# A change to a kernel

A Trainium2 kernel in raw Bass. Each change is traced through the code before it is run; then its result is given, and at the end why.

## The inputs

From the reference program:

~~~python
kernel_name = 'mk_gnn_preln_d1_gnn_r8_3a1a56'
_drawn_inputs = setup_inputs
def setup_inputs(seed: int=0):
    np.random.seed(seed)
    _w = jnp.asarray
    def _rec_inputs():
        import jax
        import jax.numpy as jnp
        _gk = jax.random.key(seed)
        x = -0.0009044 + 1 * jax.random.normal(jax.random.fold_in(_gk, 1), (12500, 32), jnp.float32)
        src = jax.random.randint(jax.random.fold_in(_gk, 2), (400000,), 0, 12500, jnp.int32)
        dst = jax.random.randint(jax.random.fold_in(_gk, 3), (400000,), 0, 12500, jnp.int32)
        _o = jnp.argsort(dst, stable=True)
        src = src[_o]
        dst = dst[_o]
        edge_attr_32 = 0.000196303 + 1.00016 * jax.random.normal(jax.random.fold_in(_gk, 11), (400000, 32), jnp.float32)
        return (x, src, dst, edge_attr_32)
    x, src, dst, edge_attr_32 = _rec_inputs()
    def _L0_gnn_setup():
        import jax, jax.numpy as jnp
        import numpy as np
        N_NODES = 6250
        N_EDGES = 100000
        X_DIM = 32
        E_DIM = 32
        HID = 64
        OUT = 32
        key = jax.random.key(seed)
        ks = jax.random.split(key, 6)
        x = jax.random.normal(ks[0], (N_NODES, X_DIM), dtype=jnp.float32)
        edge_index = jax.random.randint(ks[1], (2, N_EDGES), 0, N_NODES, dtype=jnp.int64)
        edge_attr = jax.random.normal(ks[2], (N_EDGES, E_DIM), dtype=jnp.float32)
        in_dim = 2 * X_DIM + E_DIM
        W1 = jax.random.normal(ks[3], (in_dim, HID), dtype=jnp.float32) * (1.0 / np.sqrt(in_dim))
        b1 = jnp.zeros((HID,), dtype=jnp.float32)
        W2 = jax.random.normal(ks[4], (HID, OUT), dtype=jnp.float32) * (1.0 / np.sqrt(HID))
        b2 = jnp.zeros((OUT,), dtype=jnp.float32)
        return {'x': x, 'edge_index': edge_index, 'edge_attr': edge_attr, 'W1': W1, 'b1': b1, 'W2': W2, 'b2': b2}
    _L0_gnn_all = _L0_gnn_setup()
    _L0_gnn_in = {k: v for k, v in _L0_gnn_all.items() if k in ('W1', 'b1', 'W2', 'b2')}
    del _L0_gnn_all
    return {'x': x, 'src': src, 'dst': dst, 'edge_attr_32': edge_attr_32, 'L0_gnn_W1': _L0_gnn_in['W1'], 'L0_gnn_b1': _L0_gnn_in['b1'], 'L0_gnn_W2': _L0_gnn_in['W2'], 'L0_gnn_b2': _L0_gnn_in['b2']}
def setup_inputs(seed=0):
    import zlib
    import numpy as np
    out = dict(_drawn_inputs(seed))
    spreads = {'L0_gnn_b1': (0.0, 0.1), 'L0_gnn_b2': (0.0, 0.1)}
    factors = {}
    for name, (base, spread) in spreads.items():
        noise = np.random.default_rng([zlib.crc32(name.encode()), seed]).standard_normal(out[name].shape)
        drawn = base * np.exp(spread * noise) if base else spread * noise
        out[name] = jnp.asarray(drawn.astype(out[name].dtype))
    for name, factor in factors.items():
        out[name] = (out[name] * factor).astype(out[name].dtype)
    return out
~~~

## The kernel

This version passes the check below. Parts that the changes do not touch are left out, as marked.

~~~python
from contextlib import ExitStack
import concourse.bass as bass
from concourse import mybir
F32, BF16, I32, U32 = mybir.dt.float32, mybir.dt.bfloat16, mybir.dt.int32, mybir.dt.uint32
ALU = mybir.AluOpType
ACT = mybir.ActivationFunctionType
AX_X = mybir.AxisListType.X
N, E, F, HID = 12500, 400000, 32, 64
EPS = 1e-5
P = 128
A = 4
R = 4
BLK = P * R
G = -(-E // (A * BLK))
while (E - G * BLK) % (A - 1):
    G += 1
LEN = G * BLK
S = (E - LEN) // (A - 1)
assert 0 < S <= LEN and (A - 1) * S + LEN == E
PN, NJ = 125, 100
assert PN * NJ == N
EP = E // PN
SEARCH = 640
BLOCKS = E // SEARCH
assert BLOCKS * SEARCH == E
HB = 5
NHB = NJ // HB
SLOTS = 4
PEEL = SLOTS + 1
assert (G - PEEL) % SLOTS == 0
TG = 32
NT = -(-G // TG)
ZCOL = 2000
ZDMAS = E * F // (P * ZCOL)
assert ZDMAS * P * ZCOL == E * F
D = 16
def value_or_none(v):
    return None if isinstance(v, int) and v <= 0 else v
def wait(eng, sem, v):
    if value_or_none(v) is not None:
        eng.wait_ge(sem, v)
def over_groups(eng, step):
    for g in range(PEEL):
        step(g, g % SLOTS)
    with eng.Fori(0, (G - PEEL) // SLOTS) as i:
        for k in range(SLOTS):
            step(i * SLOTS + (PEEL + k), (PEEL + k) % SLOTS)
def build(nc, x, src, dst, edge_attr, W1, b1, W2, b2, out):
    ctx = ExitStack()
    with ctx:
        def sb(name, shape, dt=F32):
            return ctx.enter_context(nc.sbuf_tensor(name, shape, dt))
        def bank(name):
            return ctx.enter_context(nc.psum_tensor(name, [P, 512], F32))
        def sem(name):
            return ctx.enter_context(nc.semaphore(name))
        h_dram = nc.dram_tensor("h_dram", [N, F], F32, kind="Internal").ap()
        dst_dram = nc.dram_tensor("dst_dram", [BLOCKS, SEARCH], F32, kind="Internal").ap()
        same_dram = nc.dram_tensor("same_dram", [E], BF16, kind="Internal").ap()
        first_rows = nc.dram_tensor("first_rows", [E + N, F], F32, kind="Internal").ap()
        run_max = nc.dram_tensor("run_max", [A * LEN + 1, F], F32, kind="Internal").ap()
        x_sb = sb("x_sb", [PN, NJ, F])
        h_sb = sb("h_sb", [PN, NJ, F])
        work = sb("work", [PN, 2 * HB * SEARCH])
        centred = work[:, 0:NJ * F].rearrange("p (j f) -> p j f", f=F)
        squared = work[:, NJ * F:2 * NJ * F].rearrange("p (j f) -> p j f", f=F)
        block_rows = work[:, :].rearrange("p (s k e) -> p s k e", s=2, k=HB)
        out_sb = work[:, 0:NJ * F].rearrange("p (j f) -> p j f", f=F)
        mean = sb("mean", [PN, NJ])
        var = sb("var", [PN, NJ])
        std = sb("std", [PN, NJ])
        rstd = sb("rstd", [PN, NJ])
        node_i = sb("node_i", [PN, NJ], I32)
        node = sb("node", [PN, NJ])
        coarse = sb("coarse", [PN, NJ])
        fine = sb("fine", [PN, NJ])
        block = sb("block", [PN, NJ])
        first = sb("first", [PN, NJ])
        nxt = sb("nxt", [PN, NJ])
        empty = sb("empty", [PN, NJ])
        tmp = sb("tmp", [PN, NJ])
        scatter_at = sb("scatter_at", [PN, NJ])
        last = sb("last", [PN, NJ])
        gather_at = sb("gather_at", [PN, NJ])
        junk = sb("junk", [PN, 2, SEARCH])
        ends_i = sb("ends_i", [1, BLOCKS], I32)
        ends_f = sb("ends_f", [1, BLOCKS])
        ends = sb("ends", [PN, BLOCKS])
        search_ix = sb("search_ix", [PN, 2 * HB], U32)
# ... lines 90 to 98 left out
        at_start = sb("at_start", [PN, A - 1, NJ])
        carry = sb("carry", [PN, A - 1, F])
        dst_i = sb("dst_i", [PN, EP], I32)
        dst_f = dst_i[:, :].bitcast(F32)
        before = sb("before", [PN, 1])
        before_i = sb("before_i", [PN, 1], I32)
        same = sb("same", [PN, EP], BF16)
        src_i = sb("src_i", [P, NT, BLK], I32)
        src_f = src_i[:, :, :].bitcast(F32)
        src_ix = sb("src_ix", [P, NT * TG, A, R], U32)
        zeros = sb("zeros", [P, ZCOL])
        ident = sb("ident", [P, P])
        ones = sb("ones", [1, PN])
        spread = sb("spread", [A, A, F], BF16)
# ... lines 113 to 120 left out
        first_at_r = sb("first_at_r", [P, 2, R, A, F])
# ... lines 122 to 124 left out
        ea_t = sb("ea_t", [P, 2, BLK])
        src_t = sb("src_t", [P, 2, BLK])
        dst_t = sb("dst_t", [P, 2, BLK])
        hid = sb("hid", [P, 2, 2, BLK])
        v_t = sb("v_t", [P, 2, BLK])
        max_t = sb("max_t", [P, 2, BLK])
        max_out = sb("max_out", [P, 2, A, R, F])
        ps_same, ps_ea, ps_src, ps_first = bank("ps_same"), bank("ps_ea"), bank("ps_src"), bank("ps_first")
        ps_hid = [bank("ps_hid0"), bank("ps_hid1")]
        ps_v, ps_back = bank("ps_v"), bank("ps_back")
        x_loaded, dst_loaded, ends_loaded, src_loaded = sem("x_loaded"), sem("dst_loaded"), sem("ends_loaded"), sem("src_loaded")
        weights_loaded, starts_loaded = sem("weights_loaded"), sem("starts_loaded")
        h_written, dst_written, same_written, rows_cleared = sem("h_written"), sem("dst_written"), sem("same_written"), sem("rows_cleared")
        zero_row_written, start_rows_read, start_rows_written = sem("zero_row_written"), sem("start_rows_read"), sem("start_rows_written")
        next_shifted = sem("next_shifted")
        zeros_made, consts_made, idents_made, src_padded = sem("zeros_made"), sem("consts_made"), sem("idents_made"), sem("src_padded")
        ln_step, std_made, h_made = sem("ln_step"), sem("std_made"), sem("h_made")
        dst_ready, same_made, ends_ready, ends_bcast, ends_copied = sem("dst_ready"), sem("same_made"), sem("ends_ready"), sem("ends_bcast"), sem("ends_copied")
        src_ready, src_turned, src_placed = sem("src_ready"), sem("src_turned"), sem("src_placed")
        coarse_done, search_staged, fine_done = sem("coarse_done"), sem("search_staged"), sem("fine_done")
        blocks_read = [sem("blocks_read0"), sem("blocks_read1")]
        place_step, first_made = sem("place_step"), sem("first_made")
        scatter_staged = sem("scatter_staged")
# ... lines 148 to 153 left out
        first_ordered, ea_ordered = sem("first_ordered"), sem("ea_ordered")
        same_spread, first_turned, ea_turned, srcs_turned = sem("same_spread"), sem("first_turned"), sem("ea_turned"), sem("srcs_turned")
        same_copied, ea_copied, src_copied, first_placed, dst_filled = sem("same_copied"), sem("ea_copied"), sem("src_copied"), sem("first_placed"), sem("dst_filled")
        hid_summed = [sem("hid_summed0"), sem("hid_summed1")]
# ... lines 158 to 162 left out
        def by_group(t):
            return bass.AP(t.tensor, 0, [[R * F, P], [S * F, A], [BLK * F, G], [1, R * F]])
# ... lines 165 to 167 left out
        max_view = run_max[0:A * LEN, :].rearrange("(a g p r) f -> p a g (r f)", a=A, g=G, p=P)
        dst_flat = dst.rearrange("(p e) -> p e", p=PN)
        block_ = ctx.enter_context(nc.Block())
        @block_.sync
        def _(sp):
            sp.dma_start(x_sb[:, :, :], x.rearrange("(p j) f -> p j f", p=PN)).then_inc(x_loaded, D)
            sp.dma_start(dst_i[:, :], dst_flat).then_inc(dst_loaded, D)
            sp.dma_start(before_i[1:PN, :], dst_flat[0:PN - 1, EP - 1:EP],
                         allow_slow_non_contiguous=True).then_inc(dst_loaded, D)
            sp.dma_start(ends_i[:, :], dst.rearrange("(o b e) -> o b e", o=1, e=SEARCH)[:, :, SEARCH - 1],
                         allow_slow_non_contiguous=True).then_inc(ends_loaded, D)
            sp.wait_ge(src_padded, 1)
            full = G // TG
            for a in range(A):
                sp.dma_start(src_i[a * TG:(a + 1) * TG, 0:full, :],
                             src[a * S:a * S + full * TG * BLK].rearrange("(t g e) -> g t e", g=TG, e=BLK)).then_inc(src_loaded, D)
                sp.dma_start(src_i[a * TG:a * TG + G - full * TG, full, :],
                             src[a * S + full * TG * BLK:a * S + LEN].rearrange("(g e) -> g e", e=BLK)).then_inc(src_loaded, D)
            sp.dma_start(start_ix[:, :], bass.AP(dst.tensor, 0, [[S, A], [1, 1]]).bitcast(U32),
                         allow_slow_non_contiguous=True).then_inc(starts_loaded, D)
            sp.dma_start(start_i[:, :], bass.AP(dst.tensor, S, [[0, PN], [S, A - 1]]),
                         allow_slow_non_contiguous=True).then_inc(starts_loaded, D)
            sp.wait_ge(consts_made, 4)
            for a in range(A):
# ... lines 192 to 195 left out
                sp.dma_start(w2_blk[a * HID:(a + 1) * HID, a, :], W2).then_inc(weights_loaded, D)
                sp.dma_start(b1_col[a * HID:(a + 1) * HID, :], b1.rearrange("(f o) -> f o", o=1)).then_inc(weights_loaded, D)
            sp.wait_ge(h_made, 1)
            sp.dma_start(h_dram.rearrange("(p j) f -> p j f", p=PN), h_sb[:, :, :]).then_inc(h_written, D)
            sp.wait_ge(dst_ready, 2)
            sp.dma_start(dst_dram.rearrange("b e -> (b e)").rearrange("(p e) -> p e", p=PN), dst_f).then_inc(dst_written, D)
            sp.wait_ge(same_made, 3)
            sp.dma_start(same_dram.rearrange("(p e) -> p e", p=PN), same[:, :]).then_inc(same_written, D)
            sp.dma_start(run_max[A * LEN:A * LEN + 1, :], zeros[0:1, 0:F]).then_inc(zero_row_written, D)
            sp.wait_ge(rows_cleared, D * ZDMAS)
            sp.wait_ge(start_rows_read, D)
            sp.dma_start(bass.AP(first_rows.tensor, 0, [[S * F, A], [1, F]]), start_rows[:, :]).then_inc(start_rows_written, D)
            sp.wait_ge(first_made, 3)
            sp.dma_start(nxt[0:PN - 1, NJ - 1:NJ], first[1:PN, 0:1], allow_slow_non_contiguous=True).then_inc(next_shifted, D)
            sp.wait_ge(same_written, D)
            def store(g, par):
                sp.wait_ge(max_copied, g + 1)
                sp.dma_start(max_view[:, :, bass.ds(g, 1), :].rearrange("p a o e -> p (a o) e"),
                             max_out[:, par, :, :, :].rearrange("p a r f -> p a (r f)")).then_inc(max_stored[par], D)
            def step(g, slot):
                wait(sp, ea_ordered, g - SLOTS + 1)
                sp.dma_start(ea_in[:, slot, :, :], ea_view[:, :, bass.ds(g, 1), :].rearrange("p a o e -> p (a o) e")).then_inc(ea_loaded[slot], D)
                wait(sp, same_spread, g - SLOTS + 1)
                sp.dma_start(same_in[:, slot, :], same_view[:, bass.ds(g, 1), :].rearrange("a o e -> a (o e)")).then_inc(same_loaded[slot], D)
                if isinstance(g, int) and g == 0:
                    for s in scattered:
                        sp.wait_ge(s, D * HB * NHB // 2)
                wait(sp, first_ordered, g - SLOTS + 1)
                sp.dma_start(first_in[:, slot, :, :], first_view[:, :, bass.ds(g, 1), :].rearrange("p a o e -> p (a o) e")).then_inc(first_loaded[slot], D)
                if not isinstance(g, int) or g >= PEEL:
                    store(g - PEEL, (slot - PEEL) % 2)
# ... lines 227 to 232 left out
            with sp.Fori(0, NHB // 2) as i:
                sp.wait_ge(final_done, i * 2 + 2)
                cols = bass.ds(i * (2 * HB), 2 * HB)
                sp.dma_start(out.rearrange("(p j) f -> p j f", p=PN)[:, cols, :], out_sb[:, cols, :]).then_inc(out_written, D)
            sp.wait_ge(out_written, D * NHB // 2)
        @block_.gpsimd
        def _(pool):
            pool.memset(zeros[:, :], 0.0).then_inc(zeros_made, 1)
            pool.memset(src_i[:, NT - 1, :], 0).then_inc(src_padded, 1)
            pool.memset(ident[:, :], 0.0).then_inc(consts_made, 1)
            pool.memset(spread[:, :, :], 0.0).then_inc(consts_made, 1)
            pool.memset(w1_blk[:, :, :, :], 0.0).then_inc(consts_made, 1)
            pool.memset(w2_blk[:, :, :], 0.0).then_inc(consts_made, 1)
            pool.memset(ones[:, :], 1.0).then_inc(idents_made, 1)
            pool.memset(before[:, :], -1.0).then_inc(idents_made, 1)
            pool.iota(node_i[:, :], pattern=[[1, NJ]], base=0, channel_multiplier=NJ).then_inc(idents_made, 1)
            pool.wait_ge(consts_made, 4)
            pool.affine_select(out=ident[:, :], in_=ident[:, :], compare_op=ALU.not_equal, fill=1.0,
                               base=0, pattern=[[-1, P]], channel_multiplier=1).then_inc(idents_made, 1)
            pool.affine_select(out=spread[:, :, :], in_=spread[:, :, :], compare_op=ALU.not_equal, fill=1.0,
                               base=0, pattern=[[-1, A], [0, F]], channel_multiplier=1).then_inc(idents_made, 1)
# ... lines 254 to 261 left out
                            in_offset=bass.IndirectOffsetOnAxis(ap=ix_ring[:, slot, a * R + r:a * R + r + 1], axis=0),
                        ).then_inc(src_gathered[slot], D)
            pool.wait_ge(starts_loaded, 2 * D)
            pool.wait_ge(h_written, D)
            pool.indirect_dma_start(out=start_rows[:, :], out_offset=None, in_=h_dram[:, :],
                                    in_offset=bass.IndirectOffsetOnAxis(ap=start_ix[:, 0:1], axis=0)).then_inc(start_rows_read, D)
            for g in range(SLOTS - 1):
                gather_group(g, g)
            def read_blocks(hb, half):
                pool.wait_ge(search_staged, hb + 1)
                pool.sem_inc(gathers_begun, 1)
                for k in range(HB):
                    pool.indirect_dma_start(
                        out=block_rows[:, half, k, :], out_offset=None, in_=dst_dram[:, :],
                        in_offset=bass.IndirectOffsetOnAxis(ap=search_ix[:, half * HB + k:half * HB + k + 1], axis=0),
                    ).then_inc(blocks_read[half], D)
            pool.wait_ge(dst_written, D)
            for half in range(2):
                read_blocks(half, half)
            with pool.Fori(1, NHB // 2) as i:
# ... lines 282 to 311 left out
                        ).then_inc(max_gathered[half], D)
        @block_.scalar
        def _(act):
            act.wait_ge(zeros_made, 1)
            cleared = first_rows[0:E, :].rearrange("n f -> (n f)").rearrange("(z p c) -> z p c", p=P, c=ZCOL)
            for z in range(ZDMAS):
                act.dma_start(cleared[z], zeros[:, :]).then_inc(rows_cleared, D)
            act.wait_ge(src_loaded, 2 * A * D)
            for t in range(NT):
                nc.scalar.copy(src_f[:, t, :], src_i[:, t, :]).then_inc(src_ready, 1)
            def place_src(t):
                act.wait_ge(src_turned, t + 1)
                bk = (ps_same, ps_ea)[t % 2]
                nc.scalar.copy(src_ix[:, t * TG:(t + 1) * TG, :, :],
                               bk[:, :].rearrange("p (r a g) -> p g a r", r=R, a=A)).then_inc(src_placed, 1)
            def stage_ix(g, slot, gathered):
                if gathered is not None:
                    act.wait_ge(src_gathered[slot], gathered)
                nc.scalar.copy(ix_ring[:, slot, :],
                               src_ix[:, bass.ds(g, 1), :, :].rearrange("p o a r -> p (o a r)")).then_inc(ix_staged, 1)
            place_src(0)
            act.wait_ge(src_placed, 1)
            for g in range(SLOTS):
                stage_ix(g, g, None)
            act.wait_ge(ln_step, 7)
            nc.scalar.activation(std[:, :], var[:, :], ACT.Sqrt).then_inc(std_made, 1)
            for t in range(1, NT):
                place_src(t)
            act.wait_ge(ends_bcast, 1)
            nc.scalar.copy(ends[:, 0:500], ps_src[0:PN, 0:500]).then_inc(ends_copied, 1)
            nc.scalar.copy(ends[:, 500:BLOCKS], ps_first[0:PN, 0:BLOCKS - 500]).then_inc(ends_copied, 1)
            act.wait_ge(src_placed, NT)
            act.wait_ge(weights_loaded, D * (4 * A + 4))
            def finish(g, par):
                act.wait_ge(v_summed, g + 1)
                wait(act, max_scanned, g - 1)
                nc.scalar.activation(v_t[:, par, :], ps_v[:, :], ACT.Identity, bias=b2_col[:, 0:1]).then_inc(v_copied, 1)
# ... lines 349 to 355 left out
            def step(g, slot, stored, landed):
                par = slot % 2
                order_rows(g, slot, landed)
                act.wait_ge(same_spread, g + 1)
                wait(act, max_scanned, g - 1)
                nc.scalar.copy(same_t[:, par, :], ps_same[:, :]).then_inc(same_copied, 1)
                act.wait_ge(ea_turned, g + 1)
                wait(act, hid_summed[1], g - 1)
                nc.scalar.copy(ea_t[:, par, :].rearrange("p (q r) -> p q r", r=R),
                               ps_ea[:, :].rearrange("p (r q) -> p q r", r=R)).then_inc(ea_copied, 1)
                if not isinstance(g, int) or g >= 1:
                    finish(g - 1, 1 - par)
                act.wait_ge(hid_summed[0], g + 1)
                wait(act, v_summed, g - 1)
                nc.scalar.activation(hid[:, par, 0, :], ps_hid[0][:, :], ACT.Relu, bias=b1_col[:, 0:1]).then_inc(hid_made[0], 1)
                if not isinstance(g, int) or g >= 1:
                    hand_out(g - 1, 1 - par, stored)
            def hand_out(g, par, stored):
                act.wait_ge(max_turned, g + 1)
                wait(act, max_stored[par], stored)
                nc.scalar.copy(max_out[:, par, :, :, :],
                               ps_back[:, :].rearrange("p (r a f) -> p a r f", r=R, a=A)).then_inc(max_copied, 1)
# ... lines 378 to 388 left out
            hand_out(G - 1, (G - 1) % 2, D * ((G - 1) // 2))
        @block_.tensor
        def _(pe):
            pe.wait_ge(idents_made, 5)
            for t in range(NT):
                pe.wait_ge(src_ready, t + 1)
                wait(pe, src_placed, t - 1)
                bk = (ps_same, ps_ea)[t % 2]
                for r in range(R):
                    mm = nc.tensor.transpose(bk[:, r * P:(r + 1) * P], src_f[:, t, r:BLK:R], ident[:, :])
                mm.then_inc(src_turned, 1)
            pe.wait_ge(ends_ready, 1)
            nc.tensor.matmul(ps_src[0:PN, 0:500], ones[0:1, :], ends_f[0:1, 0:500], start=True, stop=True)
            nc.tensor.matmul(ps_first[0:PN, 0:BLOCKS - 500], ones[0:1, :], ends_f[0:1, 500:BLOCKS],
                             start=True, stop=True).then_inc(ends_bcast, 1)
            pe.wait_ge(ends_copied, 2)
            pe.wait_ge(src_placed, NT)
            pe.wait_ge(weights_loaded, D * (4 * A + 4))
            def turn(bk, tile, buf):
                for r in range(R):
                    mm = nc.tensor.transpose(bk[:, r * P:(r + 1) * P],
                                             tile[:, buf, r, :, :].rearrange("p a f -> p (a f)"), ident[:, :])
                return mm
            def inputs(g, slot, landed):
                pe.wait_ge(same_loaded[slot], landed(D))
                wait(pe, same_copied, g)
                nc.tensor.matmul(ps_same[:, :], spread[:, :, :].rearrange("k a f -> k (a f)"), same_in[:, slot, :],
                                 start=True, stop=True).then_inc(same_spread, 1)
                pe.wait_ge(first_ordered, g + 1)
                wait(pe, dst_filled, g)
                turn(ps_first, first_at_r, slot % 2).then_inc(first_turned, 1)
                pe.wait_ge(ea_ordered, g + 1)
                wait(pe, ea_copied, g)
                turn(ps_ea, ea_at_r, slot % 2).then_inc(ea_turned, 1)
                pe.wait_ge(src_gathered[slot], landed(D * A * R))
                wait(pe, src_copied, g)
                turn(ps_src, src_in, slot).then_inc(srcs_turned, 1)
            def layer_one(g, par):
                pe.wait_ge(dst_filled, g + 1)
                pe.wait_ge(ea_copied, g + 1)
                pe.wait_ge(src_copied, g + 1)
                for q in range(2):
                    wait(pe, hid_made[q], g)
                    rows = slice(q * 2 * F, (q + 1) * 2 * F)
                    for n, (part, t) in enumerate(((1, dst_t), (2, ea_t), (0, src_t))):
                        mm = nc.tensor.matmul(ps_hid[q][:, :], w1_blk[rows, part, :, :].rearrange("k a h -> k (a h)"),
                                              t[rows, par, :], start=(n == 0), stop=(n == 2))
                    mm.then_inc(hid_summed[q], 1)
            def layer_two(g, par):
                wait(pe, v_copied, g)
# ... lines 439 to 449 left out
            def step(g, slot, landed):
                par = slot % 2
                inputs(g, slot, landed)
                if not isinstance(g, int) or g >= 1:
                    layer_two(g - 1, 1 - par)
                layer_one(g, par)
                if not isinstance(g, int) or g >= 1:
                    turn_back(g - 1, 1 - par)
# ... lines 458 to 465 left out
        @block_.vector
        def _(dve):
            V = nc.vector
            dve.wait_ge(x_loaded, D)
            V.tensor_reduce(mean[:, :], x_sb[:, :, :], AX_X, ALU.add).then_inc(ln_step, 1)
            dve.wait_ge(ln_step, 1)
            V.tensor_scalar(mean[:, :], mean[:, :], 1.0 / F, None, ALU.mult).then_inc(ln_step, 1)
            dve.wait_ge(ln_step, 2)
            V.tensor_tensor(centred, x_sb[:, :, :], mean[:, :].unsqueeze(2).broadcast_to([PN, NJ, F]), ALU.subtract).then_inc(ln_step, 1)
# ... lines 475 to 483 left out
            V.scalar_tensor_tensor(out=h_sb[:, :, :], in0=centred, scalar=0.0,
                                   in1=rstd[:, :].unsqueeze(2).broadcast_to([PN, NJ, F]),
                                   op0=ALU.max, op1=ALU.mult).then_inc(h_made, 1)
            dve.wait_ge(ends_loaded, D)
            V.tensor_copy(ends_f[:, :], ends_i[:, :]).then_inc(ends_ready, 1)
            dve.wait_ge(idents_made, 5)
            dve.wait_ge(dst_loaded, 2 * D)
            V.tensor_copy(dst_f, dst_i[:, :]).then_inc(dst_ready, 1)
            V.tensor_copy(node[:, :], node_i[:, :]).then_inc(dst_ready, 1)
            V.memset(before_i[0:1, :], -1).then_inc(same_made, 1)
            dve.wait_ge(same_made, 1)
            V.tensor_copy(before[:, :], before_i[:, :]).then_inc(same_made, 1)
            dve.wait_ge(dst_ready, 2)
            V.tensor_tensor(same[:, 1:EP], dst_f[:, 1:EP], dst_f[:, 0:EP - 1], ALU.is_equal)
            dve.wait_ge(same_made, 2)
            V.tensor_tensor(same[:, 0:1], dst_f[:, 0:1], before[:, :], ALU.is_equal).then_inc(same_made, 1)
            dve.wait_ge(ends_copied, 2)
            def count_blocks(j, buf):
                wait(dve, coarse_done, j - 1)
                V.tensor_scalar(junk[:, buf, 0:BLOCKS], ends[:, :], node[:, bass.ds(j, 1)], None, ALU.is_lt, ALU.add,
                                accum_out=coarse[:, bass.ds(j, 1)]).then_inc(coarse_done, 1)
            count_blocks(0, 0)
            count_blocks(1, 1)
            with dve.Fori(1, NJ // 2) as i:
                for buf in range(2):
                    count_blocks(i * 2 + buf, buf)
            dve.wait_ge(coarse_done, NJ)
            V.tensor_scalar(block[:, :], coarse[:, :], float(BLOCKS - 1), None, ALU.min).then_inc(coarse_done, 1)
            dve.wait_ge(coarse_done, NJ + 1)
            def stage_search(hb, half):
                V.tensor_copy(search_ix[:, half * HB:(half + 1) * HB],
                              block[:, bass.ds(hb * HB, HB)]).then_inc(search_staged, 1)
            def count_below(hb, half, landed):
                dve.wait_ge(blocks_read[half], landed)
                for k in range(HB):
                    col = bass.ds(hb * HB + k, 1)
                    if k >= 2:
                        dve.wait_ge(fine_done, hb * HB + (k - 1))
                    V.tensor_scalar(junk[:, k % 2, :], block_rows[:, half, k, :], node[:, col], None, ALU.is_lt, ALU.add,
                                    accum_out=fine[:, col]).then_inc(fine_done, 1)
                dve.wait_ge(fine_done, hb * HB + HB)
# ... lines 525 to 529 left out
                    stage_search(i * 2 + (half + 2), half)
            for half in range(2):
                count_below(NHB - 2 + half, half, D * HB * NHB // 2)
            V.scalar_tensor_tensor(out=first[:, :], in0=block[:, :], scalar=float(SEARCH), in1=fine[:, :],
                                   op0=ALU.mult, op1=ALU.add).then_inc(first_made, 1)
            V.memset(nxt[:, NJ - 1:NJ], float(E)).then_inc(first_made, 1)
            dve.wait_ge(first_made, 2)
            V.tensor_copy(nxt[:, 0:NJ - 1], first[:, 1:NJ]).then_inc(first_made, 1)
# ... lines 538 to 547 left out
            def stage_scatter(hb, half, landed):
                if landed is not None:
                    dve.wait_ge(scattered[half], landed)
                V.tensor_copy(scatter_ix[:, half * HB:(half + 1) * HB], scatter_at[:, bass.ds(hb * HB, HB)]).then_inc(place_step, 1)
                V.tensor_copy(scatter_h[:, half, :, :], h_sb[:, bass.ds(hb * HB, HB), :]).then_inc(scatter_staged, 1)
# ... lines 553 to 581 left out
            def scan_max(g, par):
                dve.wait_ge(v_copied, g + 1)
                dve.wait_ge(same_copied, g + 1)
                wait(dve, max_turned, g - 1)
                wait(dve, max_scanned, g)
                V.tensor_tensor_scan(max_t[:, par, :], same_t[:, par, :], v_t[:, par, :],
                                     0.0 if isinstance(g, int) and g == 0 else max_t[:, 1 - par, BLK - 1:BLK],
                                     ALU.mult, ALU.max).then_inc(max_scanned, 1)
            def by_edge(bk):
                return bk[:, :].rearrange("p (r q) -> p q r", r=R)
            def step(g, slot):
                par = slot % 2
                dve.wait_ge(first_turned, g + 1)
                wait(dve, hid_summed[1], g - 1)
                V.tensor_copy(dst_t[:, par, :].rearrange("p (q r) -> p q r", r=R), by_edge(ps_first)).then_inc(first_placed, 1)
                dve.wait_ge(first_placed, g + 1)
                dve.wait_ge(same_copied, g + 1)
                wait(dve, dst_filled, g)
                V.tensor_tensor_scan(dst_t[:, par, :], same_t[:, par, :], dst_t[:, par, :],
                                     0.0 if isinstance(g, int) and g == 0 else dst_t[:, 1 - par, BLK - 1:BLK],
                                     ALU.mult, ALU.max).then_inc(dst_filled, 1)
                dve.wait_ge(srcs_turned, g + 1)
                V.tensor_copy(src_t[:, par, :].rearrange("p (q r) -> p q r", r=R), by_edge(ps_src)).then_inc(src_copied, 1)
                if not isinstance(g, int) or g >= 1:
                    scan_max(g - 1, 1 - par)
                dve.wait_ge(hid_summed[1], g + 1)
                wait(dve, v_summed, g - 1)
                V.tensor_scalar(hid[:, par, 1, :], ps_hid[1][:, :], b1_col[:, 0:1], 0.0, ALU.add, ALU.max).then_inc(hid_made[1], 1)
            dve.wait_ge(weights_loaded, D * (4 * A + 4))
            over_groups(dve, step)
            scan_max(G - 1, (G - 1) % 2)
            def stage_gather(hb, half):
                V.tensor_copy(gather_ix[:, half * HB:(half + 1) * HB], gather_at[:, bass.ds(hb * HB, HB)]).then_inc(gather_staged, 1)
            STEPS = 2 * A
# ... lines 616 to 642 left out
_INS = ['x', 'src', 'dst', 'edge_attr_32', 'L0_gnn_W1', 'L0_gnn_b1', 'L0_gnn_W2', 'L0_gnn_b2']
_OUTS = [((N, F), 'float32')]
def kernel(**inputs):
# ... lines 646 to 651 left out
    for name in _INS:
        a = _np.ascontiguousarray(inputs[name])
        arrays[f"in_{name}_dram"] = a
        args.append(nc.dram_tensor(f"in_{name}_dram", a.shape, _mybir.dt.from_np(a.dtype), kind="ExternalInput").ap())
    for i, (shape, dtype) in enumerate(_OUTS):
        dt = _mybir.dt.from_np(_np.dtype(dtype))
        args.append(nc.dram_tensor(f"out_{i}_dram", shape, dt, kind="ExternalOutput").ap())
# ... lines 659 to 663 left out
~~~

## The check

Each version is built for the chip and then run in the instruction-level simulator with its race detector on. The run must end, and the outputs must be finite and agree with the reference within bounds. A version can fail by a data race, a semaphore race, a deadlock, NaN or inf, wrong values, a read of memory that it has not written, or a refusal by the build. The simulator fills memory that was never written with NaN and refuses most reads of bytes that still belong to an earlier tile.

## Change 1, to the kernel above

~~~diff
--- before.py
+++ after.py
@@ -1,7 +1,7 @@
 from contextlib import ExitStack
 import concourse.bass as bass
 from concourse import mybir
-F32, BF16, I32, U32 = mybir.dt.float32, mybir.dt.bfloat16, mybir.dt.int32, mybir.dt.uint32
+F32, BF16, I16, I32, U32 = mybir.dt.float32, mybir.dt.bfloat16, mybir.dt.int16, mybir.dt.int32, mybir.dt.uint32
 ALU = mybir.AluOpType
 ACT = mybir.ActivationFunctionType
 AX_X = mybir.AxisListType.X
@@ -55,16 +55,16 @@
         def sem(name):
             return ctx.enter_context(nc.semaphore(name))
         h_dram = nc.dram_tensor("h_dram", [N, F], F32, kind="Internal").ap()
-        dst_dram = nc.dram_tensor("dst_dram", [BLOCKS, SEARCH], F32, kind="Internal").ap()
+        dst_dram = nc.dram_tensor("dst_dram", [BLOCKS, SEARCH], I16, kind="Internal").ap()
         same_dram = nc.dram_tensor("same_dram", [E], BF16, kind="Internal").ap()
         first_rows = nc.dram_tensor("first_rows", [E + N, F], F32, kind="Internal").ap()
         run_max = nc.dram_tensor("run_max", [A * LEN + 1, F], F32, kind="Internal").ap()
         x_sb = sb("x_sb", [PN, NJ, F])
         h_sb = sb("h_sb", [PN, NJ, F])
-        work = sb("work", [PN, 2 * HB * SEARCH])
+        work = sb("work", [PN, 2 * NJ * F])
         centred = work[:, 0:NJ * F].rearrange("p (j f) -> p j f", f=F)
         squared = work[:, NJ * F:2 * NJ * F].rearrange("p (j f) -> p j f", f=F)
-        block_rows = work[:, :].rearrange("p (s k e) -> p s k e", s=2, k=HB)
+        block_rows = work[:, 0:HB * SEARCH].bitcast(I16).rearrange("p (s k e) -> p s k e", s=2, k=HB)
         out_sb = work[:, 0:NJ * F].rearrange("p (j f) -> p j f", f=F)
         mean = sb("mean", [PN, NJ])
         var = sb("var", [PN, NJ])
@@ -72,6 +72,7 @@
         rstd = sb("rstd", [PN, NJ])
         node_i = sb("node_i", [PN, NJ], I32)
         node = sb("node", [PN, NJ])
+        below_node = sb("below_node", [PN, NJ])
         coarse = sb("coarse", [PN, NJ])
         fine = sb("fine", [PN, NJ])
         block = sb("block", [PN, NJ])
@@ -82,7 +83,8 @@
         scatter_at = sb("scatter_at", [PN, NJ])
         last = sb("last", [PN, NJ])
         gather_at = sb("gather_at", [PN, NJ])
-        junk = sb("junk", [PN, 2, SEARCH])
+        junk = sb("junk", [PN, 2, SEARCH], I16)
+        signs = sb("signs", [PN, 2, BLOCKS], BF16)
         ends_i = sb("ends_i", [1, BLOCKS], I32)
         ends_f = sb("ends_f", [1, BLOCKS])
         ends = sb("ends", [PN, BLOCKS])
@@ -99,14 +101,12 @@
         at_start = sb("at_start", [PN, A - 1, NJ])
         carry = sb("carry", [PN, A - 1, F])
         dst_i = sb("dst_i", [PN, EP], I32)
-        dst_f = dst_i[:, :].bitcast(F32)
-        before = sb("before", [PN, 1])
+        dst_16 = sb("dst_16", [PN, EP], I16)
         before_i = sb("before_i", [PN, 1], I32)
         same = sb("same", [PN, EP], BF16)
         src_i = sb("src_i", [P, NT, BLK], I32)
         src_f = src_i[:, :, :].bitcast(F32)
         src_ix = sb("src_ix", [P, NT * TG, A, R], U32)
-        zeros = sb("zeros", [P, ZCOL])
         ident = sb("ident", [P, P])
         ones = sb("ones", [1, PN])
         spread = sb("spread", [A, A, F], BF16)
@@ -126,6 +126,7 @@
         src_t = sb("src_t", [P, 2, BLK])
         dst_t = sb("dst_t", [P, 2, BLK])
         hid = sb("hid", [P, 2, 2, BLK])
+        zeros = hid[:, :, :, :].rearrange("p b q e -> p (b q e)")[:, 0:ZCOL]
         v_t = sb("v_t", [P, 2, BLK])
         max_t = sb("max_t", [P, 2, BLK])
         max_out = sb("max_out", [P, 2, A, R, F])
@@ -139,8 +140,10 @@
         next_shifted = sem("next_shifted")
         zeros_made, consts_made, idents_made, src_padded = sem("zeros_made"), sem("consts_made"), sem("idents_made"), sem("src_padded")
         ln_step, std_made, h_made = sem("ln_step"), sem("std_made"), sem("h_made")
+        node_ready = sem("node_ready")
         dst_ready, same_made, ends_ready, ends_bcast, ends_copied = sem("dst_ready"), sem("same_made"), sem("ends_ready"), sem("ends_bcast"), sem("ends_copied")
         src_ready, src_turned, src_placed = sem("src_ready"), sem("src_turned"), sem("src_placed")
+        block_made = sem("block_made")
         coarse_done, search_staged, fine_done = sem("coarse_done"), sem("search_staged"), sem("fine_done")
         blocks_read = [sem("blocks_read0"), sem("blocks_read1")]
         place_step, first_made = sem("place_step"), sem("first_made")
@@ -168,14 +171,13 @@
         max_view = run_max[0:A * LEN, :].rearrange("(a g p r) f -> p a g (r f)", a=A, g=G, p=P)
         dst_flat = dst.rearrange("(p e) -> p e", p=PN)
         block_ = ctx.enter_context(nc.Block())
+        def halves(eng, to, fr, sem_):
+            cut = PN // 16 * 16
+            for lo, hi in ((0, cut), (cut, PN)):
+                eng.dma_start(to[lo:hi], fr[lo:hi]).then_inc(sem_, D)
         @block_.sync
         def _(sp):
-            sp.dma_start(x_sb[:, :, :], x.rearrange("(p j) f -> p j f", p=PN)).then_inc(x_loaded, D)
-            sp.dma_start(dst_i[:, :], dst_flat).then_inc(dst_loaded, D)
-            sp.dma_start(before_i[1:PN, :], dst_flat[0:PN - 1, EP - 1:EP],
-                         allow_slow_non_contiguous=True).then_inc(dst_loaded, D)
-            sp.dma_start(ends_i[:, :], dst.rearrange("(o b e) -> o b e", o=1, e=SEARCH)[:, :, SEARCH - 1],
-                         allow_slow_non_contiguous=True).then_inc(ends_loaded, D)
+            halves(sp, x_sb, x.rearrange("(p j) f -> p j f", p=PN), x_loaded)
             sp.wait_ge(src_padded, 1)
             full = G // TG
             for a in range(A):
@@ -183,6 +185,11 @@
                              src[a * S:a * S + full * TG * BLK].rearrange("(t g e) -> g t e", g=TG, e=BLK)).then_inc(src_loaded, D)
                 sp.dma_start(src_i[a * TG:a * TG + G - full * TG, full, :],
                              src[a * S + full * TG * BLK:a * S + LEN].rearrange("(g e) -> g e", e=BLK)).then_inc(src_loaded, D)
+            sp.dma_start(ends_i[:, :], dst.rearrange("(o b e) -> o b e", o=1, e=SEARCH)[:, :, SEARCH - 1],
+                         allow_slow_non_contiguous=True).then_inc(ends_loaded, D)
+            halves(sp, dst_i, dst_flat, dst_loaded)
+            sp.dma_start(before_i[1:PN, :], dst_flat[0:PN - 1, EP - 1:EP],
+                         allow_slow_non_contiguous=True).then_inc(dst_loaded, D)
             sp.dma_start(start_ix[:, :], bass.AP(dst.tensor, 0, [[S, A], [1, 1]]).bitcast(U32),
                          allow_slow_non_contiguous=True).then_inc(starts_loaded, D)
             sp.dma_start(start_i[:, :], bass.AP(dst.tensor, S, [[0, PN], [S, A - 1]]),
@@ -196,18 +203,22 @@
                 sp.dma_start(w2_blk[a * HID:(a + 1) * HID, a, :], W2).then_inc(weights_loaded, D)
                 sp.dma_start(b1_col[a * HID:(a + 1) * HID, :], b1.rearrange("(f o) -> f o", o=1)).then_inc(weights_loaded, D)
             sp.wait_ge(h_made, 1)
-            sp.dma_start(h_dram.rearrange("(p j) f -> p j f", p=PN), h_sb[:, :, :]).then_inc(h_written, D)
-            sp.wait_ge(dst_ready, 2)
-            sp.dma_start(dst_dram.rearrange("b e -> (b e)").rearrange("(p e) -> p e", p=PN), dst_f).then_inc(dst_written, D)
+            halves(sp, h_dram.rearrange("(p j) f -> p j f", p=PN), h_sb, h_written)
+            sp.wait_ge(dst_ready, 1)
+            halves(sp, dst_dram.rearrange("b e -> (b e)").rearrange("(p e) -> p e", p=PN), dst_16, dst_written)
             sp.wait_ge(same_made, 3)
-            sp.dma_start(same_dram.rearrange("(p e) -> p e", p=PN), same[:, :]).then_inc(same_written, D)
+            halves(sp, same_dram.rearrange("(p e) -> p e", p=PN), same, same_written)
             sp.dma_start(run_max[A * LEN:A * LEN + 1, :], zeros[0:1, 0:F]).then_inc(zero_row_written, D)
+            sp.wait_ge(zeros_made, 1)
+            cleared = first_rows[0:E, :].rearrange("n f -> (n f)").rearrange("(z p c) -> z p c", p=P, c=ZCOL)
+            for z in range(ZDMAS):
+                sp.dma_start(cleared[z], zeros[:, :]).then_inc(rows_cleared, D)
             sp.wait_ge(rows_cleared, D * ZDMAS)
             sp.wait_ge(start_rows_read, D)
             sp.dma_start(bass.AP(first_rows.tensor, 0, [[S * F, A], [1, F]]), start_rows[:, :]).then_inc(start_rows_written, D)
             sp.wait_ge(first_made, 3)
             sp.dma_start(nxt[0:PN - 1, NJ - 1:NJ], first[1:PN, 0:1], allow_slow_non_contiguous=True).then_inc(next_shifted, D)
-            sp.wait_ge(same_written, D)
+            sp.wait_ge(same_written, 2 * D)
             def store(g, par):
                 sp.wait_ge(max_copied, g + 1)
                 sp.dma_start(max_view[:, :, bass.ds(g, 1), :].rearrange("p a o e -> p (a o) e"),
@@ -237,14 +248,13 @@
             sp.wait_ge(out_written, D * NHB // 2)
         @block_.gpsimd
         def _(pool):
+            pool.memset(src_i[:, NT - 1, :], 0).then_inc(src_padded, 1)
             pool.memset(zeros[:, :], 0.0).then_inc(zeros_made, 1)
-            pool.memset(src_i[:, NT - 1, :], 0).then_inc(src_padded, 1)
             pool.memset(ident[:, :], 0.0).then_inc(consts_made, 1)
             pool.memset(spread[:, :, :], 0.0).then_inc(consts_made, 1)
             pool.memset(w1_blk[:, :, :, :], 0.0).then_inc(consts_made, 1)
             pool.memset(w2_blk[:, :, :], 0.0).then_inc(consts_made, 1)
             pool.memset(ones[:, :], 1.0).then_inc(idents_made, 1)
-            pool.memset(before[:, :], -1.0).then_inc(idents_made, 1)
             pool.iota(node_i[:, :], pattern=[[1, NJ]], base=0, channel_multiplier=NJ).then_inc(idents_made, 1)
             pool.wait_ge(consts_made, 4)
             pool.affine_select(out=ident[:, :], in_=ident[:, :], compare_op=ALU.not_equal, fill=1.0,
@@ -262,7 +272,7 @@
                             in_offset=bass.IndirectOffsetOnAxis(ap=ix_ring[:, slot, a * R + r:a * R + r + 1], axis=0),
                         ).then_inc(src_gathered[slot], D)
             pool.wait_ge(starts_loaded, 2 * D)
-            pool.wait_ge(h_written, D)
+            pool.wait_ge(h_written, 2 * D)
             pool.indirect_dma_start(out=start_rows[:, :], out_offset=None, in_=h_dram[:, :],
                                     in_offset=bass.IndirectOffsetOnAxis(ap=start_ix[:, 0:1], axis=0)).then_inc(start_rows_read, D)
             for g in range(SLOTS - 1):
@@ -275,7 +285,7 @@
                         out=block_rows[:, half, k, :], out_offset=None, in_=dst_dram[:, :],
                         in_offset=bass.IndirectOffsetOnAxis(ap=search_ix[:, half * HB + k:half * HB + k + 1], axis=0),
                     ).then_inc(blocks_read[half], D)
-            pool.wait_ge(dst_written, D)
+            pool.wait_ge(dst_written, 2 * D)
             for half in range(2):
                 read_blocks(half, half)
             with pool.Fori(1, NHB // 2) as i:
@@ -312,10 +322,6 @@
                         ).then_inc(max_gathered[half], D)
         @block_.scalar
         def _(act):
-            act.wait_ge(zeros_made, 1)
-            cleared = first_rows[0:E, :].rearrange("n f -> (n f)").rearrange("(z p c) -> z p c", p=P, c=ZCOL)
-            for z in range(ZDMAS):
-                act.dma_start(cleared[z], zeros[:, :]).then_inc(rows_cleared, D)
             act.wait_ge(src_loaded, 2 * A * D)
             for t in range(NT):
                 nc.scalar.copy(src_f[:, t, :], src_i[:, t, :]).then_inc(src_ready, 1)
@@ -333,13 +339,26 @@
             act.wait_ge(src_placed, 1)
             for g in range(SLOTS):
                 stage_ix(g, g, None)
+            act.wait_ge(ends_bcast, 1)
+            nc.scalar.copy(ends[:, 0:500], ps_src[0:PN, 0:500]).then_inc(ends_copied, 1)
+            nc.scalar.copy(ends[:, 500:BLOCKS], ps_first[0:PN, 0:BLOCKS - 500]).then_inc(ends_copied, 1)
+            act.wait_ge(dst_loaded, 3 * D)
+            nc.scalar.copy(dst_16[:, :], dst_i[:, :]).then_inc(dst_ready, 1)
             act.wait_ge(ln_step, 7)
             nc.scalar.activation(std[:, :], var[:, :], ACT.Sqrt).then_inc(std_made, 1)
             for t in range(1, NT):
                 place_src(t)
-            act.wait_ge(ends_bcast, 1)
-            nc.scalar.copy(ends[:, 0:500], ps_src[0:PN, 0:500]).then_inc(ends_copied, 1)
-            nc.scalar.copy(ends[:, 500:BLOCKS], ps_first[0:PN, 0:BLOCKS - 500]).then_inc(ends_copied, 1)
+            def count_blocks(j, buf):
+                wait(act, coarse_done, j - 1)
+                nc.scalar.activation(signs[:, buf, :], ends[:, :], ACT.Sign, bias=below_node[:, bass.ds(j, 1)], scale=-1.0,
+                                     accum_out=coarse[:, bass.ds(j, 1)]).then_inc(coarse_done, 1)
+            act.wait_ge(node_ready, 2)
+            act.wait_ge(ends_copied, 2)
+            count_blocks(0, 0)
+            count_blocks(1, 1)
+            with act.Fori(1, NJ // 2) as i:
+                for buf in range(2):
+                    count_blocks(i * 2 + buf, buf)
             act.wait_ge(src_placed, NT)
             act.wait_ge(weights_loaded, D * (4 * A + 4))
             def finish(g, par):
@@ -389,7 +408,7 @@
             hand_out(G - 1, (G - 1) % 2, D * ((G - 1) // 2))
         @block_.tensor
         def _(pe):
-            pe.wait_ge(idents_made, 5)
+            pe.wait_ge(idents_made, 4)
             for t in range(NT):
                 pe.wait_ge(src_ready, t + 1)
                 wait(pe, src_placed, t - 1)
@@ -414,23 +433,21 @@
                 wait(pe, same_copied, g)
                 nc.tensor.matmul(ps_same[:, :], spread[:, :, :].rearrange("k a f -> k (a f)"), same_in[:, slot, :],
                                  start=True, stop=True).then_inc(same_spread, 1)
-                pe.wait_ge(first_ordered, g + 1)
-                wait(pe, dst_filled, g)
-                turn(ps_first, first_at_r, slot % 2).then_inc(first_turned, 1)
                 pe.wait_ge(ea_ordered, g + 1)
                 wait(pe, ea_copied, g)
                 turn(ps_ea, ea_at_r, slot % 2).then_inc(ea_turned, 1)
                 pe.wait_ge(src_gathered[slot], landed(D * A * R))
                 wait(pe, src_copied, g)
                 turn(ps_src, src_in, slot).then_inc(srcs_turned, 1)
+                pe.wait_ge(first_ordered, g + 1)
+                wait(pe, dst_filled, g)
+                turn(ps_first, first_at_r, slot % 2).then_inc(first_turned, 1)
             def layer_one(g, par):
-                pe.wait_ge(dst_filled, g + 1)
-                pe.wait_ge(ea_copied, g + 1)
-                pe.wait_ge(src_copied, g + 1)
                 for q in range(2):
                     wait(pe, hid_made[q], g)
                     rows = slice(q * 2 * F, (q + 1) * 2 * F)
-                    for n, (part, t) in enumerate(((1, dst_t), (2, ea_t), (0, src_t))):
+                    for n, (part, t, ready) in enumerate(((2, ea_t, ea_copied), (0, src_t, src_copied), (1, dst_t, dst_filled))):
+                        pe.wait_ge(ready, g + 1)
                         mm = nc.tensor.matmul(ps_hid[q][:, :], w1_blk[rows, part, :, :].rearrange("k a h -> k (a h)"),
                                               t[rows, par, :], start=(n == 0), stop=(n == 2))
                     mm.then_inc(hid_summed[q], 1)
@@ -466,7 +483,9 @@
         @block_.vector
         def _(dve):
             V = nc.vector
-            dve.wait_ge(x_loaded, D)
+            dve.wait_ge(ends_loaded, D)
+            V.tensor_copy(ends_f[:, :], ends_i[:, :]).then_inc(ends_ready, 1)
+            dve.wait_ge(x_loaded, 2 * D)
             V.tensor_reduce(mean[:, :], x_sb[:, :, :], AX_X, ALU.add).then_inc(ln_step, 1)
             dve.wait_ge(ln_step, 1)
             V.tensor_scalar(mean[:, :], mean[:, :], 1.0 / F, None, ALU.mult).then_inc(ln_step, 1)
@@ -484,35 +503,23 @@
             V.scalar_tensor_tensor(out=h_sb[:, :, :], in0=centred, scalar=0.0,
                                    in1=rstd[:, :].unsqueeze(2).broadcast_to([PN, NJ, F]),
                                    op0=ALU.max, op1=ALU.mult).then_inc(h_made, 1)
-            dve.wait_ge(ends_loaded, D)
-            V.tensor_copy(ends_f[:, :], ends_i[:, :]).then_inc(ends_ready, 1)
-            dve.wait_ge(idents_made, 5)
-            dve.wait_ge(dst_loaded, 2 * D)
-            V.tensor_copy(dst_f, dst_i[:, :]).then_inc(dst_ready, 1)
-            V.tensor_copy(node[:, :], node_i[:, :]).then_inc(dst_ready, 1)
+            dve.wait_ge(idents_made, 4)
+            V.tensor_copy(node[:, :], node_i[:, :]).then_inc(node_ready, 1)
+            dve.wait_ge(node_ready, 1)
+            V.tensor_scalar(below_node[:, :], node[:, :], -0.5, None, ALU.add).then_inc(node_ready, 1)
+            dve.wait_ge(dst_loaded, 3 * D)
             V.memset(before_i[0:1, :], -1).then_inc(same_made, 1)
+            V.tensor_tensor(same[:, 1:EP], dst_i[:, 1:EP], dst_i[:, 0:EP - 1], ALU.is_equal).then_inc(same_made, 1)
             dve.wait_ge(same_made, 1)
-            V.tensor_copy(before[:, :], before_i[:, :]).then_inc(same_made, 1)
-            dve.wait_ge(dst_ready, 2)
-            V.tensor_tensor(same[:, 1:EP], dst_f[:, 1:EP], dst_f[:, 0:EP - 1], ALU.is_equal)
-            dve.wait_ge(same_made, 2)
-            V.tensor_tensor(same[:, 0:1], dst_f[:, 0:1], before[:, :], ALU.is_equal).then_inc(same_made, 1)
-            dve.wait_ge(ends_copied, 2)
-            def count_blocks(j, buf):
-                wait(dve, coarse_done, j - 1)
-                V.tensor_scalar(junk[:, buf, 0:BLOCKS], ends[:, :], node[:, bass.ds(j, 1)], None, ALU.is_lt, ALU.add,
-                                accum_out=coarse[:, bass.ds(j, 1)]).then_inc(coarse_done, 1)
-            count_blocks(0, 0)
-            count_blocks(1, 1)
-            with dve.Fori(1, NJ // 2) as i:
-                for buf in range(2):
-                    count_blocks(i * 2 + buf, buf)
-            dve.wait_ge(coarse_done, NJ)
-            V.tensor_scalar(block[:, :], coarse[:, :], float(BLOCKS - 1), None, ALU.min).then_inc(coarse_done, 1)
-            dve.wait_ge(coarse_done, NJ + 1)
+            V.tensor_tensor(same[:, 0:1], dst_i[:, 0:1], before_i[:, :], ALU.is_equal).then_inc(same_made, 1)
             def stage_search(hb, half):
-                V.tensor_copy(search_ix[:, half * HB:(half + 1) * HB],
-                              block[:, bass.ds(hb * HB, HB)]).then_inc(search_staged, 1)
+                cols = bass.ds(hb * HB, HB)
+                dve.wait_ge(coarse_done, hb * HB + HB)
+                V.tensor_scalar(block[:, cols], coarse[:, cols], 0.5, BLOCKS / 2, ALU.mult, ALU.add).then_inc(block_made, 1)
+                dve.wait_ge(block_made, hb * 2 + 1)
+                V.tensor_scalar(block[:, cols], block[:, cols], float(BLOCKS - 1), None, ALU.min).then_inc(block_made, 1)
+                dve.wait_ge(block_made, hb * 2 + 2)
+                V.tensor_copy(search_ix[:, half * HB:(half + 1) * HB], block[:, cols]).then_inc(search_staged, 1)
             def count_below(hb, half, landed):
                 dve.wait_ge(blocks_read[half], landed)
                 for k in range(HB):
@@ -591,6 +598,9 @@
                 return bk[:, :].rearrange("p (r q) -> p q r", r=R)
             def step(g, slot):
                 par = slot % 2
+                wait(dve, hid_summed[1], g - 1)
+                dve.wait_ge(srcs_turned, g + 1)
+                V.tensor_copy(src_t[:, par, :].rearrange("p (q r) -> p q r", r=R), by_edge(ps_src)).then_inc(src_copied, 1)
                 dve.wait_ge(first_turned, g + 1)
                 wait(dve, hid_summed[1], g - 1)
                 V.tensor_copy(dst_t[:, par, :].rearrange("p (q r) -> p q r", r=R), by_edge(ps_first)).then_inc(first_placed, 1)
@@ -600,8 +610,6 @@
                 V.tensor_tensor_scan(dst_t[:, par, :], same_t[:, par, :], dst_t[:, par, :],
                                      0.0 if isinstance(g, int) and g == 0 else dst_t[:, 1 - par, BLK - 1:BLK],
                                      ALU.mult, ALU.max).then_inc(dst_filled, 1)
-                dve.wait_ge(srcs_turned, g + 1)
-                V.tensor_copy(src_t[:, par, :].rearrange("p (q r) -> p q r", r=R), by_edge(ps_src)).then_inc(src_copied, 1)
                 if not isinstance(g, int) or g >= 1:
                     scan_max(g - 1, 1 - par)
                 dve.wait_ge(hid_summed[1], g + 1)
~~~

### Trace

1. The diff in order.
- Names and buffers: I16 added. `dst_dram` is int16. `work` shrinks to 6400 floats and `block_rows` becomes an int16 view of its first 3200. `below_node`, `signs` and `dst_16` are new, and `junk` is int16. `dst_f` and `before` go. `zeros` becomes a view of `hid`.
- Semaphores: `node_ready` and `block_made` are new.
- sync: `halves` splits the loads and stores at row 112, with counts doubled to `2 * D` or `3 * D`. The index loads move, and the clears of `first_rows` arrive from the scalar queue.
- gpsimd: `src_padded` is raised first, one `idents_made` increment is removed, and two counts are doubled.
- scalar: the clears are removed. The `ends` copies move ahead of the Sqrt and ahead of `place_src(1..)`. The `dst_16` copy and a Sign-based `count_blocks` are added.
- tensor: `idents_made` goes to 4, the turns are reordered, and layer one waits per operand.
- vector: `ends_f` comes first, `same` comes from integers, `stage_search` works by column, and `src_t` is filled earlier.

2. `work` and `block_rows`. 2·5·640 int16 are 12800 bytes, which is 3200 floats, so the view fits. It overlays `centred`. The gathers into it wait for `search_staged`, which vector raises after the `h_sb` instruction that last reads `centred`; vector runs in order. Closed by `pool.wait_ge(search_staged, hb + 1)`.

3. `idents_made`. The printed increments after the change are `ones`, the iota and two affine_selects, which makes 4. The old sum was 5 with the memset of `before`. Both waiters, tensor and vector, ask for 4, so the counts agree.

4. Load and store counts. `halves` raises its semaphore by 32. `x_loaded` is awaited at 32. `dst_loaded` gets 32 + 16 = 48 and is awaited at 48. `h_written`, `dst_written` and `same_written` are awaited at 32 in the printed lines. The `dst_16` copy raises `dst_ready` to 1, which sync awaits. These balance.

5. Arithmetic of the new count. Sign is taken of `-ends + node - 0.5`: +1 when `ends < node`, otherwise -1, never zero. With c blocks below, `coarse` is 2c - 625, and half of it plus 312.5 is c. Values up to 12499 fit int16. The `signs` rows alternate and `wait(act, coarse_done, j - 1)` guards their reuse. The Trainium skill's ScalarE page gives ACTIVATE a per-partition bias and an accumulator output, so the operand forms are legal. The values are right.

6. Scalar's new order. The suspicion is whether `ends_bcast` can arrive where scalar now waits for it. Scalar runs:
- `act.wait_ge(src_loaded, 2 * A * D)`
- NT copies raising `src_ready`
- `place_src(0)`
- four `stage_ix` calls
- `act.wait_ge(ends_bcast, 1)`
- later `for t in range(1, NT): place_src(t)`

First NT. -(-400000 // 2048) is 196, and (400000 - 196·512) = 299648 leaves remainder 2 by 3. At G = 197 the figure is 299136, which divides by 3. So G = 197 and NT = ceil(197/32) = 7.

7. Tensor's order. These lines are unchanged apart from the 4, and they are all printed. The loop over t holds `pe.wait_ge(src_ready, t + 1)` and `wait(pe, src_placed, t - 1)`. Only after the whole loop comes `pe.wait_ge(ends_ready, 1)` and the two matmuls, the second with `.then_inc(ends_bcast, 1)`.
- t = 0: threshold -1, so no wait; `src_turned` becomes 1.
- t = 1: threshold 0, so no wait; `src_turned` becomes 2.
- t = 2: needs `src_placed` 1, which `place_src(0)` gives; `src_turned` becomes 3.
- t = 3: needs `src_placed` 2.
- t = 6 would need 5.

8. Who can raise `src_placed` to 2? The only increment is in `place_src`, on scalar. Its second call, `place_src(1)`, stands after the `ends` copies and the Sqrt, all behind `act.wait_ge(ends_bcast, 1)`. The only increment of `ends_bcast` is the tensor matmul after the loop. So tensor sits at t = 3 with `src_placed` at 1, while scalar sits at `ends_bcast` 0. Each waits for the other whatever the timing. In the old order all seven `place_src` calls came before the `ends_bcast` wait, so tensor could finish its loop.

9. Could another path break the cycle? Vector raises `ends_ready` early, but that only serves tensor after the loop. No clear of either semaphore is printed. Each engine's queue has a single instruction stream, so neither wait can be passed. Vector then stops for `std_made`, sync at `h_made`, and gpsimd before the searches. The partly left out bodies `finish`, `gather_group`, `kernel`, `layer_two`, `order_rows` and `turn_back` do not stand between these waits; nothing is assumed about them.

10. `zeros` as a view of `hid`. 2·2·512 = 2048 columns cover 2000. The clears finish before `hid` is written: layer one needs `dst_filled`, hence the `first_in` loads, which sync issues after `rows_cleared`. The one-row store to `run_max` also reads `zeros`, and no printed wait before the write of `hid` names `zero_row_written`. That is a possible race. It lies behind `sp.wait_ge(h_made, 1)`, and `h_made` needs the Sqrt that scalar never reaches.

11. The rest, briefly. `src_t` is now filled before `first_turned`, and tensor turns `ps_src` before `ps_first`, so those orders match. Layer one waits for `ea_copied`, `src_copied` and `dst_filled` before the matmul that uses each, and the start and stop flags follow the new positions. The int32 equality of node ids is exact below 2^24. SBUF use shrinks by `zeros` and half of `junk`, more than the small tiles add, apart from `dst_16` at 6400 bytes, which is close to balanced by the loss of `zeros` at 8000.

12. Weighing. The tensor-scalar cycle occurs on every schedule and stops the run before the possible race on `zeros` can be reached. No printed operand suggests a refusal by the build. The forecast is a deadlock: tensor at its fourth `src` block waiting for `src_placed` 2, scalar waiting for `ends_bcast`.

Verdict before the run: it deadlocks (chance of passing: 2 in 100).

### Result

The version deadlocked.

~~~text
DeadlockException: Deadlock detected!
simulate(): machine quiescent with 36 timeline(s) still parked — deadlock:
  core 0 I-1018: parked on SemWait { wait: SyncWait { sync_type: semaphore, id: 125, ant_name: Some("ends_bcast"), wait_mode: sem_ge_imm, wait_value: Some(1), wait_reg: None }, receive_overhead_ns: 8 }
  core 0 I-1356: parked on SemWait { wait: SyncWait { sync_type: semaphore, id: 129, ant_name: Some("src_placed"), wait_mode: sem_ge_imm, wait_value: Some(2), wait_reg: None }, receive_overhead_ns: 29 }
[cut]
~~~

## Trying a fix

Step 8 found it: I-1018, parked on `ends_bcast` for 1, matches scalar, and I-1356, parked on `src_placed` for 2, matches tensor at t = 3. The rest is cut. Tensor's broadcast must come before its `src` loop, which keeps scalar's new order.

~~~diff
--- before.py
+++ after.py
@@ -410,4 +410,8 @@
         def _(pe):
             pe.wait_ge(idents_made, 4)
+            pe.wait_ge(ends_ready, 1)
+            nc.tensor.matmul(ps_src[0:PN, 0:500], ones[0:1, :], ends_f[0:1, 0:500], start=True, stop=True)
+            nc.tensor.matmul(ps_first[0:PN, 0:BLOCKS - 500], ones[0:1, :], ends_f[0:1, 500:BLOCKS],
+                             start=True, stop=True).then_inc(ends_bcast, 1)
             for t in range(NT):
                 pe.wait_ge(src_ready, t + 1)
@@ -417,8 +421,4 @@
                     mm = nc.tensor.transpose(bk[:, r * P:(r + 1) * P], src_f[:, t, r:BLK:R], ident[:, :])
                 mm.then_inc(src_turned, 1)
-            pe.wait_ge(ends_ready, 1)
-            nc.tensor.matmul(ps_src[0:PN, 0:500], ones[0:1, :], ends_f[0:1, 0:500], start=True, stop=True)
-            nc.tensor.matmul(ps_first[0:PN, 0:BLOCKS - 500], ones[0:1, :], ends_f[0:1, 500:BLOCKS],
-                             start=True, stop=True).then_inc(ends_bcast, 1)
             pe.wait_ge(ends_copied, 2)
             pe.wait_ge(src_placed, NT)
~~~

The broadcast now needs only `idents_made` and `ends_ready`, neither of which depends on scalar, and it writes banks that the loop leaves alone. No count changes. The risk is a fault hidden so far: `zeros` shares bytes with `hid`. The clears follow the `run_max` store on the sync queue, so their awaited completion should also cover its read. Left-out waits weigh a little; a pass is likely. Chance of passing: 83 in 100.

The patched version passed the check.

The run confirms that the cycle is gone and that the moved broadcast breaks nothing else in the check; the patched version was not run on a chip. The patch cures the fault. It also puts all the `src` transposes behind the wait for `ends_ready`. "must come before its `src` loop" is too strong: before the `src_placed` wait at t = 3, or scalar's later `place_src` calls before its `ends_bcast` wait, would serve.

## Why change 1 failed

The deciding rule comes from the code: each engine takes its waits in program order, and an increment behind a wait cannot be issued past it. In the starting kernel the same tensor loop was safe because scalar made all seven `place_src` calls before waiting for `ends_bcast`. A chip would hang too (not run): the Trainium skill's page on debugging hangs names an unsatisfiable set of semaphore waits as a cause.

The trace in hindsight. The forecast was right, and by the real cause. Steps 7 and 8 decided it.

Step 1 is false in "`work` shrinks to 6400 floats": the old size was 2·5·640 = 6400 and the new one is 2·100·32 = 6400, so it keeps its size. Its "counts doubled to `2 * D` or `3 * D`" is false for `dst_loaded`, whose awaited count goes from `2 * D` to `3 * D`: only one of its two loads is split.

Step 9's "Vector then stops for `std_made`" rests on a left-out line, but the cycle does not need it.

Step 10's possible race on `zeros` did not show: the patched version passed with the `run_max` store and the view of `hid` unchanged. The clears follow that store on the sync queue. Within one ring a later packet's write comes after an earlier packet's read, so the wait for `rows_cleared` can cover the store's read as well, though no wait names `zero_row_written` there.

To carry over. When a wait is moved earlier on one engine, list the increments now queued behind it and check that whatever must satisfy the wait does not need one of them first, directly or through other engines. Run a loop with a lagged threshold such as `t - 1` until its first wait that the early part cannot meet.
